# A change to a kernel

A Trainium2 kernel in raw Bass. Each change is traced through the code before it is run; then its result is given, and at the end why.

## The inputs

From the reference program:

~~~python
kernel_name = 'mk_recurrent_d1_jaxref_r4_aa4fe6'
_drawn_inputs = setup_inputs
def setup_inputs(seed: int=0):
    np.random.seed(seed)
    _w = jnp.asarray
    def _L0_attn_setup():
        import jax, jax.numpy as jnp
        import numpy as np
        D_MODEL = 512
        N_HEADS = 16
        SEQ_LEN = 512
        BATCH = 2
        BIAS_MAX = 8.0
        def alibi_bias(n_heads, seq_len, dtype):
            pos = jnp.arange(1 - seq_len, 1, dtype=dtype)
            m = jnp.arange(1, n_heads + 1, dtype=dtype) * (BIAS_MAX / n_heads)
            slopes = 1.0 / 2.0 ** m
            return pos[None, :] * slopes[:, None]
        key = jax.random.key(seed)
        k1, k2, k3 = jax.random.split(key, 3)
        s = 1.0 / np.sqrt(D_MODEL)
        x = jax.random.normal(k1, (BATCH, SEQ_LEN, D_MODEL), dtype=jnp.float32)
        Wqkv = jax.random.normal(k2, (3 * D_MODEL, D_MODEL), dtype=jnp.float32) * s
        b_qkv = jnp.zeros((3 * D_MODEL,), dtype=jnp.float32)
        Wout = jax.random.normal(k3, (D_MODEL, D_MODEL), dtype=jnp.float32) * s
        b_out = jnp.zeros((D_MODEL,), dtype=jnp.float32)
        return {'x': x, 'Wqkv': Wqkv, 'b_qkv': b_qkv, 'Wout': Wout, 'b_out': b_out}
    _L0_attn_in = _L0_attn_setup()
    def _L0_ffn_setup():
        import jax, jax.numpy as jnp
        import numpy as np
        DIM = 512
        HIDDEN = 2048
        NUM_EXPERTS = 2
        BATCH, SEQ = (4, 256)
        key = jax.random.key(seed)
        k1, k2, k3, k4 = jax.random.split(key, 4)
        x = jax.random.normal(k1, (BATCH, SEQ, DIM), dtype=jnp.float32)
        w_router = jax.random.normal(k2, (NUM_EXPERTS, DIM), dtype=jnp.float32) * (1.0 / np.sqrt(DIM))
        w_fc = jax.random.normal(k3, (NUM_EXPERTS, HIDDEN, DIM), dtype=jnp.float32) * (1.0 / np.sqrt(DIM))
        w_proj = jax.random.normal(k4, (NUM_EXPERTS, DIM, HIDDEN), dtype=jnp.float32) * (1.0 / np.sqrt(HIDDEN))
        return {'x': x, 'w_router': w_router, 'w_fc': w_fc, 'w_proj': w_proj}
    _L0_ffn_in = _L0_ffn_setup()
    _d = {'L0_attn_x': _L0_attn_in['x'], 'L0_attn_Wqkv': _L0_attn_in['Wqkv'], 'L0_attn_b_qkv': _L0_attn_in['b_qkv'], 'L0_attn_Wout': _L0_attn_in['Wout'], 'L0_attn_b_out': _L0_attn_in['b_out'], 'L0_ffn_w_router': _L0_ffn_in['w_router'], 'L0_ffn_w_fc': _L0_ffn_in['w_fc'], 'L0_ffn_w_proj': _L0_ffn_in['w_proj']}
    _x0 = _d['L0_attn_x']
    _d['L0_attn_x'] = jax.random.normal(jax.random.fold_in(jax.random.key(seed), 1), (8, 512, 512), dtype=_x0.dtype)
    del _x0
    return _d
def setup_inputs(seed=0):
    import zlib
    import numpy as np
    out = dict(_drawn_inputs(seed))
    spreads = {'L0_attn_b_qkv': (0.0, 0.1), 'L0_attn_b_out': (0.0, 0.1)}
    factors = {}
    for name, (base, spread) in spreads.items():
        noise = np.random.default_rng([zlib.crc32(name.encode()), seed]).standard_normal(out[name].shape)
        drawn = base * np.exp(spread * noise) if base else spread * noise
        out[name] = jnp.asarray(drawn.astype(out[name].dtype))
    for name, factor in factors.items():
        out[name] = (out[name] * factor).astype(out[name].dtype)
    return out
~~~

## The kernel

This version passes the check below. Parts that the changes do not touch are left out, as marked.

~~~python
import concourse.bass as bass
from concourse import mybir
from concourse.alu_op_type import AluOpType as ALU
from contextlib import ExitStack
import numpy as np
P = 128
B, S, D = 8, 512, 512
H, HD = 16, 32
TOK = B * S
KC = D // P
QB = S // P
HG = P // HD
NG = H // HG
NU = B * NG
E, HID = 2, 2048
HC = HID // 512
TT = 256
SLOTS = TOK // TT + 1
MROW = 8
MASK = -float(2 ** 40)
OOB = 8192
ROWOFF = [P * i * (i + 1) // 2 for i in range(QB)]
CAUSAL = P * QB * (QB + 1) // 2
SEG = {0: 0, 1: 512, 3: 896, 2: 1024}
TJOBS = [[0], [1, 3], [2]]
F32, F16, I32 = mybir.dt.float32, mybir.dt.float16, mybir.dt.int32
ACT = mybir.ActivationFunctionType
AX = mybir.AxisListType
RMAX = bass.bass_isa.ReduceOp.max
C_ID, C_LT, C_BASE, C_F, C_TOK, C_NSL, C_SLOT = 0, 128, 256, 768, 772, 776, 792
C_N = C_SLOT + SLOTS
# ... lines 32 to 49 left out
def wait(eng, sem, value, apart=None):
    if isinstance(value, int) and value <= 0:
        return
    eng.wait_ge(sem, value)
    if apart is not None and not isinstance(value, int):
        eng.sem_inc(apart, 1)
def within(n, lo, hi):
    return not isinstance(n, int) or lo <= n < hi
def batches(eng, iteration):
    for b in range(-1, B + 1):
        iteration(b, b % 2)
WEIGHTS = ["q", "k", "logits", "v", "o"]
JOBS = [("q", 0, 2), ("ctx", -1, 3), ("k", 0, 2), ("q", 0, 3), ("k", 0, 3),
        ("o", -1, 0), ("x", 1, 0), ("ctx", 0, 0), ("o", -1, 1), ("x", 1, 1),
        ("x", 1, 2), ("o", -1, 2), ("o", -1, 3), ("x", 1, 3),
        ("q", 1, 0), ("ctx", 0, 1), ("k", 1, 0), ("logits", 1, 0), ("v", 1, 0),
        ("v", 1, 1), ("q", 1, 1), ("ctx", 0, 2), ("k", 1, 1), ("rank", 1, 0),
        ("v", 1, 2), ("v", 1, 3)]
STEP = [(0, 1), (2,), (3,), (4,), (5, 6, 7), (8, 9), (10, 11), (12, 13),
        (14, 15), (16,), (17, 18), (19,), (20, 21), (22, 23), (24,), (25,)]
WMAX_AT = (5, 8, 12, 14)
NJOB = len(JOBS)
ABANKS = 2
S_LEAD, M_LEAD, E_LEAD, N_LEAD = 4, 3, 2, 1
def job_exists(b, pos):
    return not isinstance(b, int) or 0 <= b + JOBS[pos][1] < B
def head_at(b, n):
    return (b, n) if 0 <= n < H else ((b + 1, n - H) if n >= H else (b - 1, n + H))
def attention_block(nc, io, sc, conf, esum, mall, eslot, eint, tint, ebase):
    with ExitStack() as ctx:
        sb = lambda n, s, d: ctx.enter_context(nc.sbuf_tensor(n, s, d))
        sem = lambda n: ctx.enter_context(nc.semaphore(n))
# ... lines 82 to 107 left out
        xT = sb("xT", [P, 2, 2, KC, S], F16)
        stage = sb("stage", [P, 2, S], F32)
        pre = sb("pre", [P, 2, 2, S], F16)
        qs = sb("qs", [P, 2, HG, S], F16)
        ks = sb("ks", [P, 2, HG, S], F16)
        v = sb("v", [P, 2, QB, D], F32)
        pr = sb("pr", [P, HG, CAUSAL], F32)
        mn = sb("mn", [P, HG * QB], F32)
        den = sb("den", [P, HG * QB], F32)
        rden = sb("rden", [P, HG * QB], F32)
        pt = sb("pt", [P, 2, HG, CAUSAL], F32)
        cf = sb("cf", [P, S], F32)
        cx = sb("cx", [P, NG, 2, S], F16)
        so = sb("so", [P, QB, D], F32)
        wst = sb("wst", [P, 2048], F32)
        lg = sb("lg", [P, QB, E], F32)
# ... lines 124 to 134 left out
        psA = [ctx.enter_context(nc.psum_tensor(f"psA{i}", [P, 512], F32)) for i in range(ABANKS)]
        psS = [ctx.enter_context(nc.psum_tensor(f"psS{i}", [P, 512], F32)) for i in range(3)]
        rows = [psS[0][:, 0:P], psS[0][:, P:3 * P], psS[1][:, 0:3 * P], psS[2][:, 0:4 * P]]
        psT = [ctx.enter_context(nc.psum_tensor(f"psT{i}", [P, 512], F32)) for i in range(3)]
# ... lines 139 to 153 left out
        def weight_parts():
            for i in range(3):
                if i == 2:
                    yield wr[:, :, 0, :], wr[:, :, 1, :], wr_f[:].rearrange("p (k n) -> p k n", n=E), X_SWR
                c = slice(i * D, (i + 1) * D)
                yield (wqkv[:, :, 0, c], wqkv[:, :, 1, c],
                       wq_f.rearrange("p (k n) -> p k n", n=3 * D)[:, :, c], X_SWQ)
            yield wout[:, :, 0, :], wout[:, :, 1, :], wo_f.rearrange("p (k n) -> p k n", n=D), X_SWO
        def job_count(b, p):
            kind, db, i = JOBS[p]
            if kind in ("logits", "rank"):
                return s[kind + "_read"], b + db + 1
            n = (b + db) * QB + i
            if kind == "ctx":
                return s["ctx_staged"], n + 1
            if kind in ("q", "k"):
                return s["qk_staged"], n * 2 + 1 + (kind == "k")
            return s[{"o": "O_evac", "x": "xT_lo", "v": "V_out"}[kind]], n + 1
        def jobs(b, odd, step, kinds=("q", "k", "v", "x", "o", "logits", "rank")):
            for p in STEP[step]:
                kind, db, i = JOBS[p]
                if job_exists(b, p) and kind in kinds:
                    yield kind, b + db, i, (odd + db) % 2, psA[p % ABANKS]
        block = ctx.enter_context(nc.Block())
        @block.sync
        def _(sp):
# ... lines 180 to 188 left out
            for kc in range(KC):
                c = kc * 3 * D
                sp.dma_start(wq_f[:, c:c + 3 * D], io["wqkv"][:, c:c + 3 * D]).then_inc(wq_in[kc], 16)
            sp.dma_start(bout[:], io["bout"]).then_inc(s["bout_in"], 16)
            def stack(b, g):
# ... lines 194 to 209 left out
            def iteration(b, odd):
                if within(b, 0, B - 1):
                    for i in range(QB):
                        wait(sp, s["xn_ready"], b * QB + i + 1, s["apart_sp"])
                        sp.dma_start(xin[:, i, :], io["x"][bass.ds((b + 1) * S + i * P, P), :]
                                     ).then_inc(x_in[i], 16)
                if within(b, 0, B):
                    wait(sp, s["wmax_done"], b * 4, s["apart_sp"])
                    sp.dma_start(wst[:], io["wf"][bass.ds(b * 2, 1)].rearrange("o p n -> (o p) n")
                                 ).then_inc(s["wmax_in"], 16)
                    stack(b, 2)
                if within(b, 0, B):
                    stack(b, 3)
                if within(b, 1, B + 1):
                    for i in range(QB):
                        wait(sp, s["O_evac"], (b - 1) * QB + i + 1, s["apart_sp"])
                        sp.dma_start(io["s"][bass.ds((b - 1) * S + i * P, P), :], so[:, i, :]
                                     ).then_inc(s_out[i], 16)
                if within(b, 0, B):
                    wait(sp, s["wmax_done"], b * 4 + 2, s["apart_sp"])
                    sp.dma_start(wst[:], io["wf"][bass.ds(b * 2 + 1, 1)].rearrange("o p n -> (o p) n")
                                 ).then_inc(s["wmax_in"], 16)
                if within(b, -1, B - 1):
                    stack(b + 1, 0)
                    stack(b + 1, 1)
# ... lines 235 to 242 left out
        def _(pe):
            def bank(b, p):
# ... lines 245 to 255 left out
                return psA[p % ABANKS]
            def products(ps, pairs, mid, done):
                for n, (a, x) in enumerate(pairs):
                    if n == len(pairs) // 2:
                        mid()
                    last = nc.tensor.matmul(ps, a, x, start=(n == 0), stop=(n == len(pairs) - 1))
                last.then_inc(done, 1)
            PARTS = ((0, 0), (1, 0), (0, 1))
            def job(b, odd, p, mid):
# ... lines 265 to 302 left out
                else:
# ... lines 304 to 306 left out
                    for kc in range(KC):
                        last = nc.tensor.transpose(ps[:, kc * P:(kc + 1) * P], xn[:, i, kc * P:(kc + 1) * P],
                                                   conf[:, C_ID:C_ID + P])
                    last.then_inc(s["xT_done"], 1)
            def scores(b, h):
                g, j = h // HG, h % HG
# ... lines 313 to 323 left out
            def ptrans(b, g, j, r):
# ... lines 325 to 327 left out
                if r == 0:
                    wait(pe, s["norm_done"], (h + 1) * QB)
                ps = psT[r]
                if r < 2:
                    wait(pe, s["T_act"], h * 2 + r - 1)
                else:
                    wait(pe, s["T_dve"], h)
                kbs = TJOBS[r]
                for kb in kbs:
                    for i in range(kb, QB):
                        o = SEG[kb] - SEG[kbs[0]] + (i - kb) * P
                        c = ROWOFF[i] + kb * P
                        last = nc.tensor.transpose(ps[:, o:o + P], pr[:, j, c:c + P],
                                                   conf[:, C_ID:C_ID + P])
                last.then_inc(s["T_done"], 1)
            def pv(b, g, par, psC):
                u = b * NG + g
                wait(pe, s["T_act"], (u + 1) * 8)
                wait(pe, s["T_dve"], (u + 1) * 4)
                if g == 0:
                    wait(pe, s["V_out"], (b + 1) * QB)
                for kb in range(QB):
                    w = S - kb * P
                    for j in range(HG):
                        c = (g * HG + j) * HD
                        last = nc.tensor.matmul(
                            psC[j * HD:(j + 1) * HD, kb * P:S], v[:, par, kb, c:c + HD],
                            pt[:, g % 2, j, SEG[kb]:SEG[kb] + w], start=(kb == 0), stop=(kb == QB - 1))
                last.then_inc(s["PV_done"], 1)
            def iteration(b, odd):
                for step in range(H):
                    g, j = step // HG, step % HG
                    ptrans(b, g, j, 0)
                    todo = [p for p in STEP[step] if job_exists(b, p) and JOBS[p][0] != "ctx"]
                    def between():
                        ptrans(b, g, j, 1)
                    if not todo:
                        between()
                    for n, p in enumerate(todo):
                        job(b, odd, p, between if n == 0 else lambda: None)
                    ptrans(b, g, j, 2)
                    hb, h = head_at(b, step + S_LEAD)
                    if within(hb, 0, B):
                        scores(hb, h)
                    for p in STEP[step]:
                        if JOBS[p][0] == "ctx" and job_exists(b, p):
                            db = JOBS[p][1]
                            pv(b + db, JOBS[p][2], (odd + db) % 2, bank(b, p))
# ... lines 376 to 379 left out
        def _(act):
            def prepare():
                act.wait_ge(s["scales"], 1)
                for hi, _, src, c in weight_parts():
                    nc.scalar.activation(hi, src, ACT.Copy, scale=sc[:, c:c + 1]).then_inc(s["w_split_hi"], 1)
                act.wait_ge(s["biases"], 1)
            def read_out(kind, b, i, par, ps):
                if kind in ("q", "k"):
                    w, n = int(kind == "k"), (b * NG + i) * 2
                    wait(act, s["qk_done"], n + 1 + w)
                    wait(act, s["qk_lo"], n - 1 + w)
                    nc.scalar.activation(stage[:, w, :], ps[:], ACT.Identity,
                                         bias=bqs[:, w * NG + i:w * NG + i + 1],
                                         scale=cq[:, i:i + 1] if w == 0 else sc[:, X_CK:X_CK + 1]
                                         ).then_inc(s["qk_staged"], 1)
                elif kind == "ctx":
                    u = b * NG + i
                    wait(act, s["PV_done"], u + 1)
                    wait(act, s["ctx_lo"], u)
                    nc.scalar.activation(cf[:], ps[:], ACT.Identity, bias=bqs[:, 2 * NG + i:2 * NG + i + 1],
                                         scale=sc[:, X_CC:X_CC + 1]).then_inc(s["ctx_staged"], 1)
                elif kind == "x":
                    if i == 0:
                        wait(act, s["V_done"], (b - 1) * QB)
                        wait(act, s["qk_done"], (b - 1) * 2 * NG)
                        wait(act, s["R_done"], b - 1)
                    wait(act, s["xT_done"], b * QB + i + 1)
                    nc.scalar.activation(xT[:, par, 0, :, i * P:(i + 1) * P],
                                         ps[:].rearrange("p (k n) -> p k n", k=KC),
                                         ACT.Copy, scale=1024.0).then_inc(s["xT_hi"], 1)
                elif kind == "v":
                    wait(act, s["V_done"], b * QB + i + 1)
                    if i == 0:
                        wait(act, s["PV_done"], (b - 1) * NG)
                    nc.scalar.activation(v[:, par, i, :], ps[:], ACT.Copy,
                                         scale=2.0 ** -19).then_inc(s["V_out"], 1)
            def iteration(b, odd):
                more = within(b, -1, B - 1)
                for step in range(H):
                    g, j = step // HG, step % HG
                    if isinstance(b, int) and b == -1 and step == 8:
                        prepare()
                    hd = b * H + step
                    hb, h = head_at(b, step + E_LEAD)
                    def turned(r):
                        if not within(b, 0, B):
                            return
                        kbs = TJOBS[r]
                        w = sum(S - kb * P for kb in kbs)
                        o = SEG[kbs[0]]
                        if r == 0 and j == 0:
                            wait(act, s["PV_done"], b * NG + g - 1)
                        wait(act, s["T_done"], hd * 3 + r + 1)
                        nc.scalar.activation(pt[:, g % 2, j, o:o + w], psT[r][:, 0:w], ACT.Copy
                                             ).then_inc(s["T_act"], 1)
                    def exps(i):
                        if not within(hb, 0, B):
                            return
                        c = (h % HG) * QB + i
                        if i == 0:
                            wait(act, s["rden_done"], hb * H + h - HG + 1)
                        wait(act, s["ttr_done"], (hb * H + h) * QB + i + 1)
                        p_ = pr[:, h % HG, ROWOFF[i]:ROWOFF[i] + (i + 1) * P]
                        nc.scalar.activation(p_, p_, ACT.Exp, bias=mn[:, c:c + 1], scale=-1.0,
                                             accum_out=den[:, c:c + 1]).then_inc(s["exp_done"], 1)
                    if j == 1:
                        for args in jobs(b, odd, step - 1, ("ctx",)):
                            read_out(*args)
                    turned(0)
                    exps(0)
                    exps(1)
                    turned(1)
                    exps(2)
                    for args in jobs(b, odd, step):
                        read_out(*args)
                    exps(3)
                    if more and step == 12:
                        wait(act, s["nd_ready"], b + 2)
                        nc.scalar.activation(ex[:], nd[:], ACT.Exp).then_inc(s["rexp_done"], 1)
            batches(act, iteration)
        @block.vector
        def _(dve):
            n_setup = [0]
            def setup(ins):
                n_setup[0] += 1
                ins.then_inc(s["setup"], 1)
                dve.wait_ge(s["setup"], n_setup[0])
# ... lines 467 to 477 left out
            def pow2(dst, src):
                setup(ts(dst.bitcast(I32), src.bitcast(I32), 0x7F800000, None, ALU.bitwise_and))
            def magnitudes(step):
                def largest(c, src, *arrived):
                    for sm, value in arrived:
                        dve.wait_ge(sm, value)
                    nc.vector.tensor_reduce(am[:, c:c + 1], src, AX.X, ALU.max, apply_absolute_value=True)
                if step == 4:
                    largest(1, bqk[:, :], (s["wr_in"], 32))
                    largest(3, wr_f[:, :])
                if step == 5:
                    largest(2, wo_f, (s["w_in"], 16))
                for kc in {6: (0,), 7: (1,), 8: (2, 3)}.get(step, ()):
                    largest(4 + kc, wq_f[:, kc * 3 * D:(kc + 1) * 3 * D], (wq_in[kc], 16))
            def prepare():
                dve.wait_ge(s["const_in"], 16)
                nc.vector.tensor_copy(tid[:], conf[:, C_TOK:C_TOK + QB])
                nc.vector.tensor_copy(lt16[:], conf[:, C_LT:C_LT + P])
                nc.vector.memset(t1[:], 0.0).then_inc(s["largest"], 1)
                dve.wait_ge(s["largest"], 1)
                nc.vector.tensor_reduce(am[:, 0:1], am[:, 4:4 + KC], AX.X, ALU.max).then_inc(s["absmax"], 1)
                dve.wait_ge(s["allmax"], 1)
                setup(ts(amr[:, 0:4], amr[:, 0:4], 1e-9, None, ALU.max))
                setup(ts(amr[:, 1:2], amr[:, 0:1], float(D), amr[:, 1:2], ALU.mult, ALU.add))
                pow2(x(X_PA, 4), amr[:, 0:4])
                setup(nc.vector.reciprocal(x(X_SWQ, 4), x(X_PA, 4)))
                ts(x(X_SWQ, 4), x(X_SWQ, 4), 2.0 ** 14, None, ALU.mult).then_inc(s["scales"], 1)
                dve.wait_ge(s["scales"], 1)
                parts = list(weight_parts())
                def low_parts(n):
                    hi, lo, src, c = parts[n]
                    dve.wait_ge(s["w_split_hi"], n + 1)
                    nc.vector.scalar_tensor_tensor(out=lo, in0=src, scalar=x(c), in1=hi, op0=ALU.mult,
                                                   op1=ALU.subtract).then_inc(s["w_split_lo"], 1)
                setup(ts(x(X_T1), x(X_RPM), x(X_PA), None, ALU.mult))
                ts(x(X_CK), x(X_T1), 2.0 ** -24, None, ALU.mult)
                ts(x(X_CC), x(X_T1), 2.0 ** -20, None, ALU.mult)
                ts(x(X_CR), x(X_PAR), 2.0 ** -24, None, ALU.mult)
                ts(bqs[:], bqk[:], x(X_RPM), None, ALU.mult)
                setup(ts(cq[:], conf[:, C_F:C_F + NG], x(X_T1), None, ALU.mult))
                ts(cq[:], cq[:], 2.0 ** -30, None, ALU.mult)
                setup(nc.vector.tensor_tensor(bqs[:, 0:NG], bqs[:, 0:NG], conf[:, C_F:C_F + NG], ALU.mult))
                ts(bqs[:, 0:NG], bqs[:, 0:NG], 2.0 ** -6, None, ALU.mult).then_inc(s["biases"], 1)
                low_parts(0)
                ts(x(X_CS), x(X_PM), x(X_PAO), 2.0 ** -28, ALU.mult, ALU.mult)
                setup(ts(x(X_T0), x(X_PM), x(X_PM), 2.0 ** -22, ALU.mult, ALU.mult))
                setup(ts(nsl[:], conf[:, C_NSL:C_NSL + H], x(X_T0), None, ALU.mult))
                low_parts(1)
                setup(nc.vector.reciprocal(x(X_T0), x(X_T0)))
                setup(ts(base[:], conf[:, C_BASE:C_BASE + S], x(X_T0), None, ALU.mult))
                for n in range(2, len(parts)):
                    low_parts(n)
                dve.wait_ge(s["bout_in"], 16)
            LINKS = 17
            def iteration(b, odd):
# ... lines 533 to 535 left out
                def link(ins):
                    k[0] += 1
                    ins.then_inc(s["dve_link"], 1)
                    wait(dve, s["dve_link"], (b + 1) * LINKS + k[0], s["apart_dve"])
                def ln_stats(i):
                    wait(dve, x_in[i], (nxt + 1) * 16)
                    link(nc.vector.bn_stats(stat[:, i, :], xin[:, i, :]))
                    nc.vector.bn_aggr(mv[:, i, :], stat[:, i, :]).then_inc(s["ln_stats"], 1)
                def ln_apply(i):
                    if i == 0:
                        wait(dve, s["rstd_ready"], nxt + 1)
                    wait(dve, s["xT_done"], b * QB + i + 1)
                    nc.vector.tensor_scalar(xn[:, i, :], xin[:, i, :], mv[:, i, 0:1], rstd[:, par, i:i + 1],
                                            ALU.subtract, ALU.mult).then_inc(s["xn_ready"], 1)
                def read_out(kind, bj, i, pj, ps):
                    if kind == "x":
                        wait(dve, s["xT_hi"], bj * QB + i + 1)
# ... lines 553 to 607 left out
                    link(ts(tid[:], tid[:], float(S), None, ALU.add))
                    nc.vector.memset(rk[:, 0:1], 0.0).then_inc(s["meta_ready"], 1)
                for step in range(H):
                    g, j = step // HG, step % HG
                    if isinstance(b, int) and b == -1:
                        magnitudes(step)
                        if step == 8:
                            prepare()
                    hd = b * H + step
                    hb, h = head_at(b, step + M_LEAD)
                    def turned(r):
                        if not within(b, 0, B):
                            return
                        kbs = TJOBS[r]
                        w = sum(S - kb * P for kb in kbs)
                        o = SEG[kbs[0]]
                        if j == 0:
                            wait(dve, s["PV_done"], b * NG + g - 1)
                        wait(dve, s["T_done"], hd * 3 + r + 1)
                        nc.vector.tensor_copy(pt[:, g % 2, j, o:o + w], psT[r][:, 0:w]
                                              ).then_inc(s["T_dve"], 1)
                    def masked(i):
                        if not within(hb, 0, B):
                            return
                        if i == 0:
                            wait(dve, s["T_done"], (hb * H + h - HG + 1) * 3)
                        w = (i + 1) * P
                        c = (h % HG) * QB + i
                        wait(dve, s["S_done"], (hb * H + h) * QB + max(i, 1) + 1, s["apart_dve"])
                        nc.vector.tensor_tensor_reduce(
                            out=pr[:, h % HG, ROWOFF[i]:ROWOFF[i] + w], in0=rows[i],
                            in1=base[:, S - w:S], scale=nsl[:, h:h + 1], scalar=3e38,
                            op0=ALU.add, op1=ALU.min, accum_out=mn[:, c:c + 1]).then_inc(s["ttr_done"], 1)
                    rb, rh = head_at(b, step + N_LEAD)
                    if within(rb, 0, B):
                        wait(dve, s["exp_done"], (rb * H + rh + 1) * QB)
                        wait(dve, s["norm_done"], (rb * H + rh - HG + 1) * QB)
                        c = (rh % HG) * QB
                        nc.vector.reciprocal(rden[:, c:c + QB], den[:, c:c + QB]).then_inc(s["rden_done"], 1)
                    masked(0)
                    masked(1)
                    masked(2)
                    masked(3)
                    for args in jobs(b, odd, step, ("q", "k", "x", "o", "logits", "rank")):
                        read_out(*args)
# ... lines 653 to 663 left out
                        nc.vector.tensor_reduce(fam[:, 2:3], wst[:, lo:lo + 2048 // 2], AX.X, ALU.max,
                                                apply_absolute_value=True).then_inc(s["wmax_done"], 1)
                        dve.wait_ge(s["wmax_done"], b * 4 + m + 1)
                        nc.vector.tensor_tensor(fam[:, c:c + 1], fam[:, c:c + 1], fam[:, 2:3], ALU.max
                                                ).then_inc(s["wm_link"], 1)
                        dve.wait_ge(s["wm_link"], b * 4 + m + 1)
                    if j == (3 if g else 2):
                        pb, pg = (b, g - 1) if g else (b - 1, NG - 1)
                        if within(pb, 0, B):
                            wait(dve, s["ctx_staged"], pb * NG + pg + 1)
                            wait(dve, s["O_done"], pb * QB + 1)
                            nc.vector.tensor_copy(cx[:, pg, 0, :], cf[:]).then_inc(s["ctx_hi"], 1)
                assert not more or k[0] == LINKS, k[0]
            batches(dve, iteration)
            dve.wait_ge(s["allmax"], 2)
            setup(ts(x(X_PA1, 2), x(X_PA1, 2), 1e-9, None, ALU.max))
            setup(ts(x(X_PA1, 2).bitcast(I32), x(X_PA1, 2).bitcast(I32), 0x7F800000, None, ALU.bitwise_and))
            setup(nc.vector.reciprocal(x(X_S1, 2), x(X_PA1, 2)))
            setup(ts(x(X_S1, 2), x(X_S1, 2), 2.0 ** 14, None, ALU.mult))
# ... lines 683 to 685 left out
            LAST = SLOTS - 1
# ... lines 687 to 704 left out
        def _(pool):
            def iteration(b, odd):
                nxt, par = b + 1, 1 - odd
                more = within(b, -1, B - 1)
                for step in range(H):
                    g, j = step // HG, step % HG
                    if isinstance(b, int) and b == -1 and step == 8:
                        pool.wait_ge(s["absmax"], 1)
                        nc.gpsimd.partition_all_reduce(amr[:, 0:4], am[:, 0:4], P, RMAX
                                                       ).then_inc(s["allmax"], 1)
                    rb, rh = head_at(b, step + N_LEAD)
                    if within(rb, 0, B):
                        wait(pool, s["rden_done"], rb * H + rh + 1, s["apart_pool"])
                        for i in range(QB):
                            c = (rh % HG) * QB + i
                            p_ = pr[:, rh % HG, ROWOFF[i]:ROWOFF[i] + (i + 1) * P]
                            nc.gpsimd.tensor_scalar(p_, p_, rden[:, c:c + 1], 32768.0, ALU.mult, ALU.mult
                                                    ).then_inc(s["norm_done"], 1)
                    for kind, bj, i, _, _ in jobs(b, odd, step, ("q", "k")):
                        w = int(kind == "k")
                        wait(pool, s["qk_hi"], (bj * NG + i) * 2 + 1 + w, s["apart_pool"])
                        nc.gpsimd.tensor_tensor(pre[:, w, 1, :], stage[:, w, :], pre[:, w, 0, :],
                                                ALU.subtract).then_inc(s["qk_lo"], 1)
                    if more and step == 1:
                        wait(pool, s["ln_stats"], (nxt + 1) * QB, s["apart_pool"])
                        wait(pool, s["meta_ready"], nxt - 1, s["apart_pool"])
                        nc.gpsimd.tensor_scalar(veps[:], mv[:, :, 1], 1e-5, 1.0, ALU.add, ALU.mult
                                                ).then_inc(s["pool_link"], 1)
                        wait(pool, s["pool_link"], nxt + 1, s["apart_pool"])
                        nc.gpsimd.tensor_tensor(rstd[:, par, :], veps[:], half[:], ALU.pow
                                                ).then_inc(s["rstd_ready"], 1)
                    pb, pg = (b, g - 1) if g else (b - 1, NG - 1)
                    if j == (3 if g else 2) and within(pb, 0, B):
                        wait(pool, s["ctx_hi"], pb * NG + pg + 1, s["apart_pool"])
                        nc.gpsimd.tensor_tensor(cx[:, pg, 1, :], cf[:], cx[:, pg, 0, :], ALU.subtract
                                                ).then_inc(s["ctx_lo"], 1)
                    if more and step in (14, 15):
                        wait(pool, s["meta_ready"], nxt + 1, s["apart_pool"])
                        for i in (2 * step - 28, 2 * step - 27):
                            nc.gpsimd.indirect_dma_start(
                                out=io["meta"], out_offset=bass.IndirectOffsetOnAxis(ap=pos[:, i:i + 1], axis=0),
                                in_=meta[:, i, :], in_offset=None).then_inc(s["meta_out"], 16)
# ... lines 747 to 752 left out
GR = HID // 256
LEAD = 2
def ahead_of(n, c, lead):
    return n + (c + lead) // GR, (c + lead) % GR
def halves(n):
    return 1 if n == SLOTS - 1 else TT // P
def ffn_block(nc, io, sc, conf, mall, eslot, eint, tint, ebase):
    with ExitStack() as ctx:
        sb = lambda n, s, d: ctx.enter_context(nc.sbuf_tensor(n, s, d))
        sem = lambda n: ctx.enter_context(nc.semaphore(n))
        NP = 2 * HC
        NH = TT // P
        HP, RING = 1024, 4
# ... lines 766 to 780 left out
        psF = [ctx.enter_context(nc.psum_tensor(f"psF{i}", [P, 512], F32)) for i in range(2)]
        psX = [ctx.enter_context(nc.psum_tensor(f"psX{i}", [P, 512], F32)) for i in range(NH)]
        psY = [[ctx.enter_context(nc.psum_tensor(f"psY{i}{h}", [P, 512], F32)) for h in range(NH)]
# ... lines 784 to 791 left out
        PRE = 2
        def arrived(n, r, ring):
            return (n - (r % ring) + ring) * (16 * NH // ring) - 16 * (NH - halves(n))
        def part(t, n):
            return t.rearrange("p (k n) -> p k n", k=2)[:, :, 0:halves(n) * P]
        def slots(eng, step):
            for n in range(-2, SLOTS + 1):
                step(n, n % 4)
# ... lines 800 to 803 left out
        def weights_due(n, c):
            at = n * GR + c
            if at < -LEAD or at >= GR * PRE:
                return range(0)
            first = (0, 2)[at + LEAD] if at < 0 else 5 + 2 * at
            return range(first, min(first + (2, 3)[at == 1 - LEAD], len(order)))
        @block.sync
        def _(sp):
            stored_as = [sp.value_load(ebase[0:1, e:e + 1], min_val=0, max_val=NP) for e in range(E)]
            for k, n in enumerate(order):
                if k >= RING:
                    sp.wait_ge(s["ws_lo"], k - RING + 1)
                c = n % 2 * HP
                sp.dma_start(wstage[:, k % RING, :], io["wf"][bass.ds(stored_as[n // 2 // NP] + n // 2 % NP, 1), :, c:c + HP]
                             .rearrange("o p n -> (o p) n")).then_inc(w_in[k % RING], 16)
        @block.tensor
        def _(pe):
            def expert(n):
                return pe.value_load(eint[0:1, bass.ds(n, 1)], min_val=0, max_val=1)
            def w(e, piece, hl, c, n):
                return wf[:, bass.ds(e, 1), piece, hl, c:c + n].rearrange("p o n -> p (o n)")
            def xtrans(n, h):
                k = n * NH + h
                wait(pe, s["ln_done"], k + 1)
                wait(pe, s["X_lo"], k - NH + 1)
                for kc in range(KC):
                    last = nc.tensor.transpose(psX[h][:, kc * P:(kc + 1) * P], xn[:, kc * P:(kc + 1) * P],
                                               conf[:, C_ID:C_ID + P])
                last.then_inc(s["X_done"], 1)
            def up(n, r, c, e):
                t, hc = n * GR + c, c // 2
# ... lines 835 to 840 left out
                for k in range(2):
                    col = (2 * (c % 2) + k) * P
                    m = 0
                    for hl, parts in ((0, (0, 1)), (1, (0,))):
                        for kc in range(KC):
                            for x in parts:
# ... lines 847 to 849 left out
                                m += 1
                last.then_inc(s["F_done"], 1)
            def down(n, r, c, e):
                t, hc = n * GR + c, c // 2
# ... lines 854 to 858 left out
                for k in range(2):
                    q = 2 * (c % 2) + k
                    for m, (x, hl) in enumerate(((0, 0), (1, 0), (0, 1))):
                        for h in range(halves(n)):
                            last = nc.tensor.matmul(psY[r % 2][h][:], aT[:, c % 4, x, k, h * P:(h + 1) * P],
                                                    w(e, 2 * hc + 1, hl, q * 512, 512),
                                                    start=(c == 0 and k == 0 and m == 0),
                                                    stop=(c == GR - 1 and k == 1 and m == 2))
                last.then_inc(s["Y_done"], 1)
            def step(n, r):
                here, ahead = within(n, 0, SLOTS), within(n + 1, 0, SLOTS)
                e0 = expert(n) if here else None
                e1 = expert(n + 1) if ahead else None
                for c in range(GR):
                    nu, cu = ahead_of(n, c, LEAD)
                    if within(nu, 0, SLOTS):
                        up(nu, r + (cu < c), cu, e1 if cu < c else e0)
                    if c in (1, 3) and ahead and (c - 1) // 2 < halves(n + 1):
                        xtrans(n + 1, (c - 1) // 2)
                    if here:
                        down(n, r, c, e0)
            slots(pe, step)
        @block.scalar
        def _(act):
            def split(due):
                for k in due:
                    e, q, h = order[k] // (2 * NP), order[k] // 2 % NP, order[k] % 2 * HP
                    act.wait_ge(w_in[k % RING], (k // RING + 1) * 16)
                    c = X_S1 + q % 2
                    nc.scalar.activation(wf[:, e, q, 0, h:h + HP], wstage[:, k % RING, :], ACT.Copy,
                                         scale=sc[:, c:c + 1]).then_inc(s["ws_hi"], 1)
            def relu(n, c):
                t = n * GR + c
                wait(act, s["F_done"], t + 1)
                wait(act, s["f_sum"], t - 1)
                nc.scalar.activation(part(rl[:, c % 2, :], n), part(psF[c % 2][:], n), ACT.Relu, scale=2.0 ** -28
                                     ).then_inc(s["f_relu"], 1)
            def ahi(n, c):
                t = n * GR + c
                wait(act, s["a_ready"], t + 1)
                wait(act, s["Y_done"], t - 3)
                nc.scalar.activation(aT[:, c % 4, 0, :, 0:halves(n) * P], part(a[:, c % 2, :], n), ACT.Copy
                                     ).then_inc(s["U_hi"], 1)
            def step(n, r):
                for c in range(GR):
                    split(weights_due(n, c))
                    if c in (2, 4) and within(n + 1, 0, SLOTS) and (c - 2) // 2 < halves(n + 1):
                        h = (c - 2) // 2
                        wait(act, s["X_done"], (n + 1) * NH + h + 1)
                        if h == 0:
                            wait(act, s["F_done"], n * GR)
                        nc.scalar.activation(xT[:, (r + 1) % 2, 0, :, h * P:(h + 1) * P],
                                             psX[h][:].rearrange("p (k n) -> p k n", k=KC), ACT.Copy, scale=1024.0
# ... lines 912 to 918 left out
                    if c == 0 and within(n - 1, 0, SLOTS):
                        for h in range(halves(n - 1)):
                            wait(act, s["z_ready"], (n - 1) * NH + h + 1)
                            nc.scalar.activation(gt[:, h, :], z[:, h, :], ACT.Tanh, scale=0.5
                                                 ).then_inc(s["g_tanh"], 1)
            slots(act, step)
        @block.vector
        def _(dve):
# ... lines 927 to 930 left out
            LK = 4
            def split(due):
                for k in due:
                    e, q, h = order[k] // (2 * NP), order[k] // 2 % NP, order[k] % 2 * HP
                    dve.wait_ge(s["ws_hi"], k + 1)
                    c = X_S1 + q % 2
                    stt(out=wf[:, e, q, 1, h:h + HP], in0=wstage[:, k % RING, :], scalar=sc[:, c:c + 1],
                        in1=wf[:, e, q, 0, h:h + HP], op0=ALU.mult, op1=ALU.subtract).then_inc(s["ws_lo"], 1)
            def fetch(n, r):
                tile = dve.value_load(tint[0:1, bass.ds(n, 1)], min_val=0, max_val=TOK // P - halves(n))
                src = mall[:, bass.ds(tile, halves(n)), :].rearrange("p h c -> p (h c)")
                nc.vector.tensor_copy(rec[:, r % 4, 0:halves(n) * MROW], src)
                nc.vector.tensor_copy(gidx[:, r % 4, 0:halves(n)], src.rearrange("p (h c) -> p h c", c=MROW)[:, :, 0]
                                      ).then_inc(s["idx_ready"], 1)
            def total(n, c):
                t = n * GR + c
                wait(dve, s["f_relu"], t + 1)
                wait(dve, s["U_lo"], t - 1)
                wait(dve, s["U_hi"], t - 1)
                nc.vector.scalar_tensor_tensor(out=part(a[:, c % 2, :], n), in0=part(psF[c % 2][:], n),
                                               scalar=2.0 ** -28, in1=part(rl[:, c % 2, :], n),
                                               op0=ALU.mult, op1=ALU.add
                                               ).then_inc(s["f_sum"], 1)
            def alo(n, c):
                t = n * GR + c
                wait(dve, s["U_hi"], t + 1)
                tn = halves(n) * P
                tt(aT[:, c % 4, 1, :, 0:tn], part(a[:, c % 2, :], n), aT[:, c % 4, 0, :, 0:tn], ALU.subtract).then_inc(s["U_lo"], 1)
# ... lines 959 to 963 left out
                def link(ins):
                    k[0] += 1
                    ins.then_inc(s["f_link"], 1)
                    dve.wait_ge(s["f_link"], (n - 1) * LK + k[0])
# ... lines 968 to 1017 left out
            def gather(dst, src, n, r, sm):
                for h in range(halves(n)):
                    nc.gpsimd.indirect_dma_start(
                        out=dst[:, h, :], out_offset=None, in_=src,
                        in_offset=bass.IndirectOffsetOnAxis(ap=gidx[:, r % 4, h:h + 1], axis=0)).then_inc(sm, 16)
# ... lines 1023 to 1044 left out
def build(nc, x, wqkv, bqkv, wout, bout, wr, wf, const, out):
    io = {"x": x, "wqkv": wqkv, "bqkv": bqkv, "wout": wout, "bout": bout, "wr": wr, "wf": wf,
          "const": const, "out": out,
          "s": nc.dram_tensor("attn_out", [TOK, D], F32).ap(),
          "meta": nc.dram_tensor("route", [TOK, MROW], F32).ap(),
          "qk": nc.dram_tensor("qk_parts", [2, 2, 2, P, S], F16).ap()}
    with ExitStack() as ctx:
        sc = ctx.enter_context(nc.sbuf_tensor("sc", [P, X_N], F32))
        conf = ctx.enter_context(nc.sbuf_tensor("conf", [P, C_N], F32))
        esum = ctx.enter_context(nc.sbuf_tensor("esum", [P, 1], F32))
        mall = ctx.enter_context(nc.sbuf_tensor("mall", [P, TOK // P, MROW], F32))
        eslot = ctx.enter_context(nc.sbuf_tensor("eslot", [P, SLOTS], F32))
        eint = ctx.enter_context(nc.sbuf_tensor("eint", [P, SLOTS], I32))
        tint = ctx.enter_context(nc.sbuf_tensor("tint", [P, SLOTS], I32))
        ebase = ctx.enter_context(nc.sbuf_tensor("ebase", [P, E], I32))
        attention_block(nc, io, sc, conf, esum, mall, eslot, eint, tint, ebase)
        ffn_block(nc, io, sc, conf, mall, eslot, eint, tint, ebase)
def kernel(L0_attn_x, L0_attn_Wqkv, L0_attn_b_qkv, L0_attn_Wout, L0_attn_b_out,
# ... lines 1063 to 1065 left out
    def lhs(w, k):
        w = np.asarray(w)
        return np.ascontiguousarray(w.T.reshape(k, P, -1).transpose(1, 0, 2).reshape(P, -1))
# ... lines 1069 to 1081 left out
    args = [nc.dram_tensor("in_" + n, a.shape, mybir.dt.from_np(a.dtype), kind="ExternalInput").ap()
            for n, a in arrays.items()]
    args.append(nc.dram_tensor("out_x", (TOK, D), F32, kind="ExternalOutput").ap())
# ... lines 1085 to 1088 left out
~~~

## The check

Each version is built for the chip and then run in the instruction-level simulator with its race detector on. The run must end, and the outputs must be finite and agree with the reference within bounds. A version can fail by a data race, a semaphore race, a deadlock, NaN or inf, wrong values, a read of memory that it has not written, or a refusal by the build. The simulator fills memory that was never written with NaN and refuses most reads of bytes that still belong to an earlier tile.

## Change 1, to the kernel above

~~~diff
--- before.py
+++ after.py
@@ -59,18 +59,18 @@
     for b in range(-1, B + 1):
         iteration(b, b % 2)
 WEIGHTS = ["q", "k", "logits", "v", "o"]
-JOBS = [("q", 0, 2), ("ctx", -1, 3), ("k", 0, 2), ("q", 0, 3), ("k", 0, 3),
-        ("o", -1, 0), ("x", 1, 0), ("ctx", 0, 0), ("o", -1, 1), ("x", 1, 1),
-        ("x", 1, 2), ("o", -1, 2), ("o", -1, 3), ("x", 1, 3),
-        ("q", 1, 0), ("ctx", 0, 1), ("k", 1, 0), ("logits", 1, 0), ("v", 1, 0),
-        ("v", 1, 1), ("q", 1, 1), ("ctx", 0, 2), ("k", 1, 1), ("rank", 1, 0),
-        ("v", 1, 2), ("v", 1, 3)]
-STEP = [(0, 1), (2,), (3,), (4,), (5, 6, 7), (8, 9), (10, 11), (12, 13),
+JOBS = [("k", 0, 2), ("ctx", -1, 3), ("q", 0, 3), ("k", 0, 3), ("v", 0, 3), ("x", 1, 0),
+        ("o", -1, 0), ("x", 1, 1), ("ctx", 0, 0), ("o", -1, 1), ("x", 1, 2),
+        ("o", -1, 2), ("x", 1, 3), ("q", 1, 0), ("k", 1, 0), ("ctx", 0, 1), ("o", -1, 3),
+        ("logits", 1, 0), ("v", 1, 0), ("q", 1, 1), ("k", 1, 1), ("ctx", 0, 2), ("v", 1, 1), ("rank", 1, 0),
+        ("v", 1, 2), ("q", 1, 2)]
+STEP = [(0, 1), (2,), (3,), (4, 5), (6, 7, 8), (9, 10), (11, 12), (13,),
         (14, 15), (16,), (17, 18), (19,), (20, 21), (22, 23), (24,), (25,)]
 WMAX_AT = (5, 8, 12, 14)
 NJOB = len(JOBS)
 ABANKS = 2
-S_LEAD, M_LEAD, E_LEAD, N_LEAD = 4, 3, 2, 1
+RP = 5
+S_LEAD, M_LEAD, E_LEAD, R_LEAD, N_LEAD = 5, 4, 3, 2, 1
 def job_exists(b, pos):
     return not isinstance(b, int) or 0 <= b + JOBS[pos][1] < B
 def head_at(b, n):
@@ -111,10 +111,10 @@
         qs = sb("qs", [P, 2, HG, S], F16)
         ks = sb("ks", [P, 2, HG, S], F16)
         v = sb("v", [P, 2, QB, D], F32)
-        pr = sb("pr", [P, HG, CAUSAL], F32)
-        mn = sb("mn", [P, HG * QB], F32)
-        den = sb("den", [P, HG * QB], F32)
-        rden = sb("rden", [P, HG * QB], F32)
+        pr = sb("pr", [P, RP, CAUSAL], F32)
+        mn = sb("mn", [P, RP * QB], F32)
+        den = sb("den", [P, RP * QB], F32)
+        rden = sb("rden", [P, RP * QB], F32)
         pt = sb("pt", [P, 2, HG, CAUSAL], F32)
         cf = sb("cf", [P, S], F32)
         cx = sb("cx", [P, NG, 2, S], F16)
@@ -337,7 +337,7 @@
                     for i in range(kb, QB):
                         o = SEG[kb] - SEG[kbs[0]] + (i - kb) * P
                         c = ROWOFF[i] + kb * P
-                        last = nc.tensor.transpose(ps[:, o:o + P], pr[:, j, c:c + P],
+                        last = nc.tensor.transpose(ps[:, o:o + P], pr[:, h % RP, c:c + P],
                                                    conf[:, C_ID:C_ID + P])
                 last.then_inc(s["T_done"], 1)
             def pv(b, g, par, psC):
@@ -435,11 +435,11 @@
                     def exps(i):
                         if not within(hb, 0, B):
                             return
-                        c = (h % HG) * QB + i
+                        c = ((hb * H + h) % RP) * QB + i
                         if i == 0:
-                            wait(act, s["rden_done"], hb * H + h - HG + 1)
+                            wait(act, s["rden_done"], hb * H + h - RP + 1)
                         wait(act, s["ttr_done"], (hb * H + h) * QB + i + 1)
-                        p_ = pr[:, h % HG, ROWOFF[i]:ROWOFF[i] + (i + 1) * P]
+                        p_ = pr[:, (hb * H + h) % RP, ROWOFF[i]:ROWOFF[i] + (i + 1) * P]
                         nc.scalar.activation(p_, p_, ACT.Exp, bias=mn[:, c:c + 1], scale=-1.0,
                                              accum_out=den[:, c:c + 1]).then_inc(s["exp_done"], 1)
                     if j == 1:
@@ -630,20 +630,14 @@
                         if not within(hb, 0, B):
                             return
                         if i == 0:
-                            wait(dve, s["T_done"], (hb * H + h - HG + 1) * 3)
+                            wait(dve, s["T_done"], (hb * H + h - RP + 1) * 3)
                         w = (i + 1) * P
-                        c = (h % HG) * QB + i
+                        c = ((hb * H + h) % RP) * QB + i
                         wait(dve, s["S_done"], (hb * H + h) * QB + max(i, 1) + 1, s["apart_dve"])
                         nc.vector.tensor_tensor_reduce(
-                            out=pr[:, h % HG, ROWOFF[i]:ROWOFF[i] + w], in0=rows[i],
+                            out=pr[:, (hb * H + h) % RP, ROWOFF[i]:ROWOFF[i] + w], in0=rows[i],
                             in1=base[:, S - w:S], scale=nsl[:, h:h + 1], scalar=3e38,
                             op0=ALU.add, op1=ALU.min, accum_out=mn[:, c:c + 1]).then_inc(s["ttr_done"], 1)
-                    rb, rh = head_at(b, step + N_LEAD)
-                    if within(rb, 0, B):
-                        wait(dve, s["exp_done"], (rb * H + rh + 1) * QB)
-                        wait(dve, s["norm_done"], (rb * H + rh - HG + 1) * QB)
-                        c = (rh % HG) * QB
-                        nc.vector.reciprocal(rden[:, c:c + QB], den[:, c:c + QB]).then_inc(s["rden_done"], 1)
                     masked(0)
                     masked(1)
                     masked(2)
@@ -673,6 +667,12 @@
                             wait(dve, s["ctx_staged"], pb * NG + pg + 1)
                             wait(dve, s["O_done"], pb * QB + 1)
                             nc.vector.tensor_copy(cx[:, pg, 0, :], cf[:]).then_inc(s["ctx_hi"], 1)
+                    rb, rh = head_at(b, step + R_LEAD)
+                    if within(rb, 0, B):
+                        wait(dve, s["exp_done"], (rb * H + rh + 1) * QB)
+                        wait(dve, s["norm_done"], (rb * H + rh - RP + 1) * QB)
+                        c = ((rb * H + rh) % RP) * QB
+                        nc.vector.reciprocal(rden[:, c:c + QB], den[:, c:c + QB]).then_inc(s["rden_done"], 1)
                 assert not more or k[0] == LINKS, k[0]
             batches(dve, iteration)
             dve.wait_ge(s["allmax"], 2)
@@ -716,8 +716,8 @@
                     if within(rb, 0, B):
                         wait(pool, s["rden_done"], rb * H + rh + 1, s["apart_pool"])
                         for i in range(QB):
-                            c = (rh % HG) * QB + i
-                            p_ = pr[:, rh % HG, ROWOFF[i]:ROWOFF[i] + (i + 1) * P]
+                            c = ((rb * H + rh) % RP) * QB + i
+                            p_ = pr[:, (rb * H + rh) % RP, ROWOFF[i]:ROWOFF[i] + (i + 1) * P]
                             nc.gpsimd.tensor_scalar(p_, p_, rden[:, c:c + 1], 32768.0, ALU.mult, ALU.mult
                                                     ).then_inc(s["norm_done"], 1)
                     for kind, bj, i, _, _ in jobs(b, odd, step, ("q", "k")):
~~~

### Trace

1. The diff, hunk by hunk.
 - `JOBS`/`STEP`: same 26 positions, new order. Adds `RP = 5`; leads become S 5, M 4, E 3, R 2, N 1. Touches banks `psA[p % 2]` and the q/k/x/v/o/ctx semaphores.
 - `pr`, `mn`, `den`, `rden`: 4 slots become 5.
 - `ptrans`: reads `pr[:, h % RP, ...]`.
 - `exps` (ScalarE): slot is the global head modulo 5; `rden_done` wait with `- RP`.
 - `masked` (VectorE): same slot rule; `T_done` wait with `- RP`. The reciprocal block leaves this place.
 - The reciprocal reappears at the end of the step with `R_LEAD`; its `exp_done` and `norm_done` waits go with it.
 - GpSimd normalisation: slot modulo 5.

2. Is the slot in `ptrans` the same as the writers' slot? The lines defining `h` there are left out, but `wait(pe, s["norm_done"], (h + 1) * QB)` and `wait(pe, s["T_act"], h * 2 + r - 1)` use `h` as a running count over all batches. So it is the global head. Head 16 (batch 1, head 0) goes to slot 1 in `masked`, `exps`, the pool and `ptrans`. All four agree.

3. Is a slot of `pr` rewritten too early? For global head 5 (slot 0), `masked(0)` waits `T_done >= (5 - 5 + 1) * 3 = 3`, which is all three transposes of head 0. For head 127 it waits 123 * 3 = 369, all transposes of head 122, also slot 2. `mn` of head 0 was read by its exps, which precede its normalisation and therefore its transposes. `den`: `exps` of head 5 waits `rden_done >= 1`, the reciprocal that read head 0's `den`. `rden`: the reciprocal of head 5 waits `norm_done >= (5 - 5 + 1) * 4 = 4`, the four pool instructions that read it. No slot hazard here.

4. Do the new leads form a cycle? In step t VectorE masks head t+4, then takes the reciprocal of t+2; the exponentials of t+2 were issued by ScalarE in step t-1. In step t GpSimd normalises t+1, whose reciprocal VectorE issued in step t-1. PE transposes t, normalised in step t-1. `masked` of t+4 needs the transposes of t-1, issued by PE in step t-1. Every need points to an earlier step. The lines of `scores` are partly left out, but its head t+5 is ahead of the mask of step t+1.

5. Does space or legality change? `pr` grows by 1280 * 4 = 5120 bytes per partition and the three small tensors by 16 bytes each. The total cannot be formed, because several allocations are left out. Operands keep their kinds and engines: PE transposes from SBUF to PSUM, GpSimd stays in SBUF.

6. The new table, listed by step: 0: k2, ctx3 of the previous batch; 1: q3; 2: k3; 3: v3, x0 of the next batch; 4: o0, x1, ctx0; 5: o1, x2; 6: o2, x3; 7: position 13, `("q", 1, 0)`; 8: k0, ctx1; 9: o3; 10: logits, v0; 11: q1; 12: k1, ctx2; 13: v1, rank; 14: v2; 15: q2. In the old table q0 of the next batch was position 14, in step 8, and step 7 held o3 and x3.

7. Do q and k still arrive for the scores? Head 8 is scored at step 3; q2 ran at step 15 of the previous iteration and k2 at step 0. Head 12 is at step 7, after q3 and k3 at steps 1 and 2. Head 16 is at step 11, after q0 and k0 at steps 7 and 8. Head 20 is at step 15, after q1 and k1. The q/k alternation also holds, so counts such as `n * 2 + 1 + (kind == "k")` rise in order. V: batch b needs v3 at step 3 before `pv` of ctx0 at step 4, and `V_out >= (b + 1) * QB` is reached by ScalarE in step 3. The ctx positions stay at steps 0, 4, 8 and 12, so the `j == 1` read-out with `step - 1` still finds them.

8. The first trip, b = -1, needs separate care, since the weights are prepared inside it. Which jobs run there? `job_exists(-1, pos)` demands `0 <= -1 + db`, so only db = 1 jobs: x0 (step 3), x1, x2, x3 (step 6), then q0 at step 7. When are the weights prepared? ScalarE runs `if isinstance(b, int) and b == -1 and step == 8: prepare()`, VectorE the same `if step == 8`, and GpSimd's `partition_all_reduce` is also under `step == 8`. None of these lines is in the diff.

9. What does ScalarE do in step 7 of b = -1? No head work: `turned` needs b in range, and head 10 of batch -1 in `exps` is out of range. Then `for args in jobs(b, odd, step)` yields ("q", 0, 0, ...), and `read_out` runs `wait(act, s["qk_done"], n + 1 + w)` with n = 0, w = 0: `qk_done >= 1`. ScalarE cannot reach `prepare` until this passes.

10. Who raises `qk_done` to 1? Only PE's first q product over the split `wqkv`. Its high part is written by ScalarE in `prepare` (`.then_inc(s["w_split_hi"], 1)`), its low part by VectorE's `low_parts(0)`, also in step 8. The exact wait of the q branch of `job` is left out. Yet `WEIGHTS = ["q", "k", "logits", "v", "o"]` follows the order of `weight_parts()`, and a passing kernel under the race detector has to order this first product after both splits. With that ordering PE stands before the q product until ScalarE has passed step 8, while ScalarE stands in step 7 for that product. That is a closed cycle.

11. Could another engine open it? VectorE's q read-out in step 7 is left out, but it consumes what ScalarE stages: `qk_staged` is incremented only after step 9's wait. If VectorE is held there, its own `prepare`, hence `scales` and `biases`, never runs. Even if VectorE proceeded, `low_parts(0)` waits `w_split_hi >= 1`, which only ScalarE's `prepare` gives. GpSimd's step 7 waits `qk_hi >= 1` before `absmax` and `allmax` in step 8, so it is held too. Besides, `bqs` and `cq`, the bias and scale of this ScalarE instruction, are written only in VectorE's `prepare`. No printed line lets any of them past.

12. Was the old order free of this? There q0 was in step 8, and each engine calls its step-8 preparation at the top of the step, before the jobs. Moving one position across that boundary is what creates the cycle. x3, the last job before it, needs no weights: its scale is the constant 1024.0.

13. Weighing. The ring of five slots and the moved reciprocal close. The decisive place is q0 of batch 0 in step 7 of the opening iteration, one step before the weight preparation on three in-order engines. The stop does not depend on schedule. Were PE's weight wait absent, the same place would instead read unwritten weights, but the passing kernel makes that unlikely. The forecast is a hang before any score is formed.

Verdict before the run: it deadlocks (chance of passing: 3 in 100).

### Result

The version deadlocked.

~~~text
DeadlockException: Deadlock detected!
simulate(): machine quiescent with 32 timeline(s) still parked — deadlock:
  core 0 I-11787: parked on SemWait { wait: SyncWait { sync_type: semaphore, id: 122, ant_name: Some("qk_hi"), wait_mode: sem_ge_imm, wait_value: Some(1), wait_reg: None }, receive_overhead_ns: 35 }
  core 0 I-6545: parked on SemWait { wait: SyncWait { sync_type: semaphore, id: 120, ant_name: Some("qk_done"), wait_mode: sem_ge_imm, wait_value: Some(1), wait_reg: None }, receive_overhead_ns: 8 }
[cut]
~~~

## Trying a fix

Steps 9 to 11 found it: the printed `qk_done` wait for 1 is ScalarE's, the `qk_hi` wait for 1 GpSimd's; the rest is cut. Q0 must follow the step-8 preparation. Swapping it with o3 also puts o3 before VectorE's step-7 `O_done` wait.

~~~diff
--- before.py
+++ after.py
@@ -62,5 +62,5 @@
 JOBS = [("k", 0, 2), ("ctx", -1, 3), ("q", 0, 3), ("k", 0, 3), ("v", 0, 3), ("x", 1, 0),
         ("o", -1, 0), ("x", 1, 1), ("ctx", 0, 0), ("o", -1, 1), ("x", 1, 2),
-        ("o", -1, 2), ("x", 1, 3), ("q", 1, 0), ("k", 1, 0), ("ctx", 0, 1), ("o", -1, 3),
+        ("o", -1, 2), ("x", 1, 3), ("o", -1, 3), ("q", 1, 0), ("ctx", 0, 1), ("k", 1, 0),
         ("logits", 1, 0), ("v", 1, 0), ("q", 1, 1), ("k", 1, 1), ("ctx", 0, 2), ("v", 1, 1), ("rank", 1, 0),
         ("v", 1, 2), ("q", 1, 2)]
~~~

Step 7 then holds o3 alone, step 8 q0 and ctx1, step 9 k0, so all three engines prepare first. O3 reading `cx` at step 9 would likely have stopped VectorE's overwrite of `cx[:, 0]` in step 7; that closes too. K0 at step 9 still precedes head 16's scores at step 11. The remaining risk is in left-out waits of `bank`, `stack` and `scores`, and in the space total; the ring and leads close as traced. Chance of passing: 82 in 100.

The patched version passed the check.

The run confirms that the opening iteration now gets past the weight preparation; the patched version was not run on a chip. The patch cures the fault. It gives up the earlier q0 and k0: positions 14 to 16 again hold q0, ctx1 and k0, and o3 is again in step 7, now at position 13, where x3 stood. The ring, the leads and the other moves stay. The patch is more than the swap that the try names, since k0 moves behind ctx1 in the list as well. That o3 had to come before the `O_done` wait is a guess at left-out increments, and no run tested that move alone.

## Why change 1 failed

An in-order engine cannot wait for work that depends on its own later instruction; the rule follows from the code's waits. Before the change q0 stood in step 8, where each engine's preparation comes ahead of the jobs of that step, and that order protected it. A chip would hang too: the Trainium skill's page "Debugging Trainium Hangs" names an unsatisfiable set of semaphore waits as a cause.

The trace in hindsight. Steps 8 to 11 decided it, and they hold. Step 10 rested on the left-out q branch of `job`; the result settles that the product never completed, though PE's wait is still not shown. Step 1 is loose: `("q", 0, 2)` becomes `("q", 1, 2)` and `("v", 1, 3)` becomes `("v", 0, 3)`, so the table is more than reordered.

One place went unexamined. The moved reciprocal follows `wait(dve, s["O_done"], pb * QB + 1)`, reached for pg = 0 in step 7, while the change put o3 in step 9. If that count includes o3, PE's `ptrans` of head 9 and VectorE would wait on each other. The increments of `O_done` are not printed, so this stays unproven, and so do the claims in steps 4 and 13 that every need points to an earlier step and that the moved reciprocal closes; the patched version has o3 in step 7, where VectorE's jobs come before that wait.

To carry over. When a schedule table moves a job earlier, compare its step in the opening iteration with the step of any one-time preparation that it needs, on every in-order engine that serves the job.
